# A change to a kernel

A Trainium2 kernel in raw Bass for eight cores. Each change is traced through the code before it is run; then its result is given, and at the end why.

## The inputs

From the reference program:

~~~python
kernel_name = 'mk_hybrid_d1_jaxref_1024_9b812c'
~~~

The reference program's inputs, by name, type and shape, before any split over the cores:

~~~text
L0_attn_a_x: float32 [8, 4096, 1024]
L0_attn_a_Wq: float32 [1024, 1024]
L0_attn_a_bq: float32 [1024]
L0_attn_a_Wk: float32 [1024, 1024]
L0_attn_a_bk: float32 [1024]
L0_attn_a_Wv: float32 [1024, 1024]
L0_attn_a_bv: float32 [1024]
L0_attn_a_Wo: float32 [1024, 1024]
L0_attn_a_bo: float32 [1024]
L0_attn_b_Wq: float32 [1024, 1024]
L0_attn_b_Wk: float32 [1024, 192]
L0_attn_b_Wv: float32 [1024, 192]
L0_attn_b_key_decoder: float32 [32, 16, 3, 2]
L0_attn_b_value_decoder: float32 [16, 192, 64]
L0_attn_b_Wproj: float32 [1024, 1024]
L0_ffn_w1: float32 [1024, 4096]
L0_ffn_b1: float32 [4096]
L0_ffn_w2: float32 [4096, 1024]
L0_ffn_b2: float32 [1024]
~~~

## The kernel

This version passes the check below. Parts that the changes do not touch are left out, as marked.

~~~python
import numpy as np
import ml_dtypes
from contextlib import ExitStack
import concourse.bass as bass
import concourse.mybir as mybir
from concourse.bass_utils import run_bass_kernel_spmd
F32 = mybir.dt.float32
BF16 = mybir.dt.bfloat16
AF = mybir.ActivationFunctionType
ALU = mybir.AluOpType
BFNP = ml_dtypes.bfloat16
D = 1024
S = 4096
NT = 8
NC = 8
H = 16
HD = 64
# ... lines 18 to 31 left out
        E = stack.enter_context
# ... lines 33 to 68 left out
    def sem(self, name):
        if name not in self.sems:
            self.sems[name] = self.stack.enter_context(self.nc.semaphore(name))
        return self.sems[name]
    def wsem(self, i):
        return self.sem(f"w_loaded{i}")
def feat(dram, c0, width=512):
    return dram[:, c0:c0 + width].rearrange("(t p) s -> p t s", p=128)
def chunked(buf, width=512):
    return buf[:, :].rearrange("p (t s) -> p t s", s=width)
def stage_end(k):
    k.stage += 1
    done = k.sem("stage_done")
    nc = k.nc
    nc.tensor.drain().then_inc(done, 1)
    nc.scalar.drain().then_inc(done, 1)
    nc.vector.drain().then_inc(done, 1)
    nc.gpsimd.drain().then_inc(done, 1)
    nc.sync.drain().then_inc(done, 1)
    nc.tensor.wait_ge(done, 5 * k.stage)
    nc.scalar.wait_ge(done, 5 * k.stage)
    nc.vector.wait_ge(done, 5 * k.stage)
    nc.gpsimd.wait_ge(done, 5 * k.stage)
    nc.sync.wait_ge(done, 5 * k.stage)
# ... lines 93 to 101 left out
def load_w(k, i, dst, src):
    k.nc.gpsimd.dma_start(dst, src).then_inc(k.wsem(i), 16)
# ... lines 104 to 145 left out
def kv_pe(k, m):
# ... lines 147 to 156 left out
    def keys(j):
# ... lines 158 to 162 left out
        for half in range(2):
            hs = slice(half * 512, half * 512 + 512)
            for kt in range(NT):
                if j == 0 and half == 0:
                    t.wait_ge(k.wsem(kt), 16)
                t.matmul(pk[:, hs], k.xnt[kt][:, sl],
                         m["wA"][:, kt * D + half * 512:kt * D + half * 512 + 512],
                         start=(kt == 0), stop=False)
            if j == 0 and half == 0:
# ... lines 172 to 174 left out
    def product(c):
        t.wait_ge(k.sem("k_acted"), 8 * (c + 1))
        for tt in range(8):
            j = c * 8 + tt
            for half in range(2):
                ins = t.matmul(m["pks"][half * 32:half * 32 + 1, :], k.ones_c16[:, :],
                               m["kb"][j % NKB][:, half * 512:half * 512 + 512],
                               start=(j == 0), stop=(j == NJT - 1))
        ins.then_inc(k.sem("ks_full"), 1)
        for ft in range(NT):
            for dh in range(2):
# ... lines 186 to 188 left out
                for tt in range(8):
                    j = c * 8 + tt
                    ins = t.matmul(m["pg"][dh][:, :],
# ... lines 192 to 210 left out
    for dh in range(2):
        for et in range(NT):
# ... lines 213 to 215 left out
            pg = m["pg"][n % 2]
            for ft in range(NT):
                t.matmul(pg[:, :], m["wv"][:, ft * D + et * 128:ft * D + et * 128 + 128],
                         m["kb"][ft][:, dh * 512:dh * 512 + 512], start=(ft == 0), stop=False)
            t.matmul(pg[:, :], m["bv16"][:, et * 128:et * 128 + 128],
# ... lines 221 to 225 left out
    for dt in range(NT):
        for oh in range(2):
# ... lines 228 to 230 left out
            for et in range(NT):
                ins = t.matmul(m["pg"][n % 2][:, :], m["xn"][et][:, dt * 128:dt * 128 + 128],
# ... lines 233 to 235 left out
def kv_act(k, m):
    a = k.nc.scalar
    def rstd(j):
# ... lines 239 to 241 left out
        a.drain()
# ... lines 243 to 265 left out
        ins = a.activation(m["kb"][ft][:, :], m["G32"][ft][:, :], AF.Copy)
    ins.then_inc(k.sem("g16_set"), 1)
def kv_dve(k, m):
    v = k.nc.vector
    def stats(j):
# ... lines 271 to 275 left out
        v.drain()
# ... lines 277 to 279 left out
    def apply(j):
# ... lines 281 to 283 left out
        v.drain()
# ... lines 285 to 292 left out
    def add(c):
        for ft in range(NT):
            for dh in range(2):
# ... lines 296 to 298 left out
                if c == 0:
                    v.tensor_copy(m["G32"][ft][:, ds],
                                  m["pg"][dh][:, :]).then_inc(k.sem("g_added"), 1)
                else:
                    v.tensor_tensor(m["G32"][ft][:, ds], m["G32"][ft][:, ds], m["pg"][dh][:, :],
# ... lines 304 to 309 left out
    v.drain().then_inc(k.sem("ones_set"), 1)
# ... lines 311 to 324 left out
    for half in range(2):
        hs = slice(half * 512, half * 512 + 512)
        v.tensor_copy(m["r_ks"][:, hs], m["pks"][half * 32:half * 32 + 1, :])
        ins = v.tensor_single_scalar(m["r_ksz"][:, hs], m["pks"][half * 32:half * 32 + 1, :], 1e-6,
# ... lines 329 to 331 left out
    v.drain()
    for ft in range(0, NT, 2):
        ins = v.tensor_copy(m["kb"][ft][:, :], m["G32"][ft][:, :])
    ins.then_inc(k.sem("g16_set"), 1)
    for dh in range(2):
        for et in range(NT):
            n = dh * NT + et
            v.wait_ge(k.sem("kv_full"), n + 1)
            v.tensor_copy(m["xn"][et][:, dh * 512:dh * 512 + 512],
                          m["pg"][n % 2][:, :]).then_inc(k.sem("kv_copied"), 1)
    for dt in range(NT):
        for oh in range(2):
            n = dt * 2 + oh
            v.wait_ge(k.sem("m_full"), n + 1)
            v.tensor_copy(m["wv"][:, dt * D + oh * 512:dt * D + oh * 512 + 512],
                          m["pg"][n % 2][:, :]).then_inc(k.sem("m_copied"), 1)
# ... lines 348 to 350 left out
def kv(k, m):
    nc = k.nc
    with ExitStack() as pa:
        E = pa.enter_context
# ... lines 355 to 372 left out
        m["ppk"] = [E(nc.psum_tensor(f"ppk{i}", [128, 1024], F32)) for i in range(2)]
        m["ptr"] = E(nc.psum_tensor("ptr", [128, 1024], BF16))
        m["pg"] = [E(nc.psum_tensor(f"pg_{i}", [128, 512], F32)) for i in range(2)]
        m["pks"] = E(nc.psum_tensor("pks", [33, 512], F32))
# ... lines 377 to 382 left out
    stage_end(k)
def mln_pe(k, i, xs, xsq, pmean, psq, square, n):
    t = k.nc.tensor
    if i > 0:
        t.wait_ge(k.sem("fln_var"), i)
    t.wait_ge(k.sem(square), n)
    for f in range(NT):
        t.matmul(pmean[:, :], k.mean_w[:, :], xs[f], start=(f == 0), stop=(f == NT - 1))
    for f in range(NT):
        ins = t.matmul(psq[:, :], k.mean_w[:, :], xsq[:, f * 512:(f + 1) * 512],
                       start=(f == 0), stop=(f == NT - 1))
    ins.then_inc(k.sem("fln_sums"), 1)
def mln_stats_act(k, i, m):
    a = k.nc.scalar
    a.wait_ge(k.sem("fln_sums"), i + 1)
    if i % 8 > 0:
        a.wait_ge(k.sem("fln_done"), i)
    a.activation(m["mean"][:, :], m["pmean"][:, :], AF.Copy)
    a.activation(m["var"][:, :], m["pmean"][:, :], AF.Square).then_inc(k.sem("fln_mean"), 1)
def mln_rstd_act(k, i, m):
    a = k.nc.scalar
    a.wait_ge(k.sem("fln_var"), i + 1)
    a.activation(m["var"][:, :], m["var"][:, :], AF.Ln)
    a.drain()
    a.activation(m["rstd"][:, :], m["var"][:, :], AF.Exp, scale=-0.5).then_inc(k.sem("fln_rstd"), 1)
def mln_var_dve(k, i, m):
    v = k.nc.vector
    v.wait_ge(k.sem("fln_mean"), i + 1 - 8 * (i >= 16))
    v.scalar_tensor_tensor(m["var"][:, :], m["psq"][:, :], EPS, m["var"][:, :],
                           op0=ALU.add, op1=ALU.subtract).then_inc(k.sem("fln_var"), 1)
def mln_apply(v, k, m, xf, c0, f0, n):
    xo = k.xnt_all[:, :].rearrange("p (t s) -> p t s", s=S)[:, f0:f0 + n, c0:c0 + 512]
    v.tensor_tensor(xo, chunked(xf)[:, f0:f0 + n, :],
                    m["mean"][:, None, :].broadcast_to([128, n, 512]), ALU.subtract)
    v.drain()
    return v.tensor_tensor(xo, xo, m["rstd"][:, None, :].broadcast_to([128, n, 512]), ALU.mult)
def mln_piece_dve(k, i, m, xf, c0, f0, n):
    v = k.nc.vector
    if f0 == 0:
        v.wait_ge(k.sem("fln_rstd"), i + 1)
    ins = mln_apply(v, k, m, xf, c0, f0, n)
    if f0 + n == NT:
        ins.then_inc(k.sem("fln_done"), 1)
def mln_tiles(k, E, tag):
    nc = k.nc
    m = {n: E(nc.sbuf_tensor(f"{tag}_{n}", [128, 512], F32)) for n in ("mean", "var", "rstd")}
# ... lines 429 to 435 stand in the diff
    for ch in range(8):
        b = ch % 2
        if ch >= 2:
            q.wait_ge(k.sem(f"res_out{b}"), 16 * (ch // 2))
            q.wait_ge(k.sem("fln_done"), ch - 1)
        q.dma_start(chunked(m["xf"][b]), feat(k.xT, ch * 512)).then_inc(k.sem(f"res_in{b}"), 16)
        if ch > 0:
# ... lines 443 to 448 stand in the diff
    q.wait_ge(k.sem("res_out1"), 64)
def ctx_pe(k, m):
    t = k.nc.tensor
    def queries(ch, o0, o1):
        for ot in range(o0, o1):
            n = ch * NT + ot
            if n >= 3:
                t.wait_ge(k.sem("q_acted"), n - 2)
            for kt in range(NT):
                if n == 0:
                    t.wait_ge(k.wsem(kt), 32)
                ins = t.matmul(m["ppq"][n % 3][:, :],
                               m["wA"][:, kt * D + ot * 128:kt * D + ot * 128 + 128],
                               k.xnt[kt][:, ch * 512:ch * 512 + 512],
                               start=(kt == 0), stop=(kt == NT - 1))
            ins.then_inc(k.sem("q_full"), 1)
    def sums(ch):
        mln_pe(k, ch, [k.xnt[f][:, ch * 512:ch * 512 + 512] for f in range(NT)],
               m["xsq"], m["pmean"], m["psq"], "c_square", NT * (ch + 1))
    queries(0, 0, 8)
    for ch in range(8):
        if ch + 1 < 8:
            queries(ch + 1, 0, 3)
# ... lines 472 to 483 left out
        for ot in range(NT):
# ... lines 485 to 492 left out
def ctx_act(k, m):
    a = k.nc.scalar
    def queries(ch, o0, o1):
        for ot in range(o0, o1):
# ... lines 497 to 502 left out
            a.drain()
# ... lines 504 to 507 left out
    for ch in range(8):
# ... lines 509 to 522 left out
        a.drain()
        a.activation(m["rz"][:, :], m["rz"][:, :], AF.Exp, scale=-1.0).then_inc(k.sem("z_recip"), 1)
        for ot in range(NT):
            os_ = slice(ot * 512, ot * 512 + 512)
            a.wait_ge(k.sem("x1_summed"), ch * NT + ot + 1)
            a.activation(k.xnt[ot][:, ch * 512:ch * 512 + 512], m["xf"][ch % 2][:, os_], AF.Copy)
            a.activation(m["xsq"][:, os_], m["xf"][ch % 2][:, os_],
                         AF.Square).then_inc(k.sem("c_square"), 1)
def ctx_dve(k, m):
# ... lines 532 to 542 left out
    v.drain().then_inc(k.sem("bq_set"), 1)
    for ot in range(NT):
        query(0, ot)
    for ch in range(8):
        b = ch % 2
        for ot in range(NT):
# ... lines 549 to 552 left out
            if ot >= 4 and ch > 0:
                mln_piece_dve(k, ch - 1, m, m["xf"][1 - b], (ch - 1) * 512, ot - 4, 1)
        v.wait_ge(k.sem(f"res_in{b}"), 16 * (ch // 2 + 1))
        v.wait_ge(k.sem("z_recip"), ch + 1)
        for ot in range(NT):
# ... lines 558 to 560 left out
            v.tensor_tensor(m["ot"][n % 2][:, :], m["ppo"][n % 2][:, :], m["rz"][:, :],
                            ALU.mult).then_inc(k.sem("o_scaled"), 1)
            v.drain()
            v.scalar_tensor_tensor(m["xf"][b][:, osl], m["ot"][n % 2][:, :], m["boc"][:, ot:ot + 1],
                                   m["xf"][b][:, osl], op0=ALU.add,
                                   op1=ALU.add).then_inc(k.sem("x1_summed"), 1)
            if ch > 0 and ot % 2 == 0:
                mln_piece_dve(k, ch - 1, m, m["xf"][1 - b], (ch - 1) * 512, 4 + ot // 2, 1)
    mln_var_dve(k, 7, m)
    mln_piece_dve(k, 7, m, m["xf"][1], 7 * 512, 0, 8)
def ctx_pool(k, m):
    for b in range(8):
        k.nc.gpsimd.wait_ge(k.sem("x1_summed"), 7 * b + 2)
        cast_w2(k, b)
def ctx(k, m, ring):
    nc = k.nc
    with ExitStack() as pb:
        E = pb.enter_context
        m["qch"] = [E(nc.sbuf_tensor(f"qch{i}", [128, NT * 512], BF16)) for i in range(2)]
        m["xf"] = [E(nc.sbuf_tensor(f"p1_xf{i}", [128, NT * 512], F32)) for i in range(2)]
        m["xsq"] = E(nc.sbuf_tensor("p1_xsq", [128, NT * 512], BF16))
        m["u"] = [E(nc.sbuf_tensor(f"qu{i}", [128, 512], F32)) for i in range(2)]
        m["e"] = [E(nc.sbuf_tensor(f"qe{i}", [128, 512], BF16)) for i in range(2)]
        m["ot"] = [E(nc.sbuf_tensor(f"ot{i}", [128, 512], F32)) for i in range(2)]
        m["rz"] = E(nc.sbuf_tensor("p1_rz", [128, 512], F32))
        for n in ("bqc", "boc", "nbq", "bq1"):
            m[n] = E(nc.sbuf_tensor(f"p1_{n}", [128, NT], F32))
        m.update(mln_tiles(k, E, "p1"))
        m["ppq"] = [E(nc.psum_tensor(f"ppq{i}", [128, 512], F32)) for i in range(3)]
# ... lines 590 to 597 stand in the diff
def linear_attention(k, ring):
    nc = k.nc
    with ExitStack() as outer:
        E = outer.enter_context
        m = {
            "wA": E(nc.sbuf_tensor("wA", [128, NT * D], BF16)),
            "wv": E(nc.sbuf_tensor("wv", [128, NT * D], BF16)),
            "ksb": E(nc.sbuf_tensor("ksb", [128, NT * 128], BF16)),
        }
        kv(k, m)
# ... lines 608 to 613 stand in the diff
        self.i, self.m, self.xsq, self.square, self.stores = i, m, xsq, square, stores
def tail_over(eng, k, tail):
    eng.wait_ge(k.sem("fln_done"), tail.i + 1)
    for name, n in tail.stores.items():
        eng.wait_ge(k.sem(name), n)
def ring_start(k, ring, r):
    q = k.nc.sync
    if r == 0:
        q.wait_ge(k.sem("w1_cast"), 16 * 8)
    for n in range(NB):
        q.dma_start(ring[n][:, :], k.w1b[:, n * 4096:n * 4096 + 4096]
# ... lines 625 to 645 stand in the diff
    for C in range(4):
        n = r * 4 + C
        if C > 0:
            g.wait_ge(k.sem("ff_out"), 64 * n)
# ... lines 650 to 660 stand in the diff
def ff_pe(k, m, r, tail):
    t = k.nc.tensor
    pph, pyo, ring, h = m["pph"], m["pyo"], m["ring"], m["h"]
    def ln_sums(i):
        c0 = i * HALF
        t.wait_ge(k.sem("fln_cast"), i + 1)
        t.wait_ge(k.sem("fln_var"), 8 + i)
        for f in range(NT):
            t.matmul(m["pmean"][:, :], k.mean_w[:, :], k.xnt[f][:, c0:c0 + HALF],
                     start=(f == 0), stop=(f == NT - 1))
        t.wait_ge(k.sem("fln_square"), i + 1)
        for f in range(NT):
            ins = t.matmul(m["psq"][:, :], k.mean_w[:, :], m["xsq"][:, f * HALF:(f + 1) * HALF],
                           start=(f == 0), stop=(f == NT - 1))
        ins.then_inc(k.sem("fln_sums"), 1)
# ... lines 676 to 682 stand in the diff
            for half in range(2):
                u = ((r * 4 + C) * NJ + jt) * 2 + half
                c0 = C * 1024 + half * HALF
                if u >= 3:
                    t.wait_ge(k.sem("h_acted"), u - 2)
                for kt in range(NT):
                    ws = (jt % 4) * D + kt * 128
                    ins = t.matmul(pph[u % 3][:, :], w[:, ws:ws + 128],
                                   k.xnt[kt][:, c0:c0 + HALF],
                                   start=(kt == 0), stop=(kt == NT - 1))
                ins.then_inc(k.sem("pph_full"), 1)
# ... lines 694 to 723 stand in the diff
    def ln_rstd(i):
        a.wait_ge(k.sem("fln_var"), 8 + i + 1)
        a.activation(m["var"][:, :], m["var"][:, :], AF.Ln)
        a.drain()
        a.activation(m["rstd"][:, :], m["var"][:, :], AF.Exp,
                     scale=-0.5).then_inc(k.sem("fln_rstd"), 1)
    for C in range(4):
        for jt in range(NJ):
            if C == 0 and jt == 0:
                mln_stats_act(k, tail.i, tail.m)
            if C == 0 and jt == 1:
                mln_rstd_act(k, tail.i, tail.m)
# ... lines 736 to 757 stand in the diff
        c0 = i * HALF
        hs = (i % 2) * HALF
        for f in range(NT):
# ... lines 761 to 767 stand in the diff
        v.tensor_copy(m["mean"][:, :], m["pmean"][:, :])
        v.drain()
        v.tensor_tensor(m["rstd"][:, :], m["mean"][:, :], m["mean"][:, :], ALU.mult)
        v.drain()
        v.scalar_tensor_tensor(m["var"][:, :], m["psq"][:, :], EPS, m["rstd"][:, :],
                               op0=ALU.add, op1=ALU.subtract).then_inc(k.sem("fln_var"), 1)
        for f in range(NT):
# ... lines 775 to 780 stand in the diff
            ins = v.tensor_tensor(k.xnt[f][:, c0:c0 + HALF], k.xnt[f][:, c0:c0 + HALF],
# ... lines 782 to 803 stand in the diff
                                      offset=end - (NB - i) * 8192) for i in range(NB)]
def ff(k, r, src, dst, ring, tail):
    nc = k.nc
    with ExitStack() as p:
        E = p.enter_context
        m = {
            "ring": ring,
            "h": E(nc.sbuf_tensor(f"f{r}h", [128, NJ * 1024], BF16)),
            "xf": E(nc.sbuf_tensor(f"f{r}xf", [128, NT * 1024], F32)),
            "pmean": E(nc.psum_tensor(f"f{r}pmean", [128, 512], F32)),
            "psq": E(nc.psum_tensor(f"f{r}psq", [128, 512], F32)),
            "pph": [E(nc.psum_tensor(f"f{r}pph{i}", [128, 512], F32)) for i in range(3)],
            "pyo": [E(nc.psum_tensor(f"f{r}pyo{i}", [128, 512], F32)) for i in range(2)],
        }
        if r == 0:
            m["xsq"] = E(nc.sbuf_tensor("fxsq", [128, NT * HALF], BF16))
            m["mean"] = E(nc.sbuf_tensor("fmean", [128, HALF], F32))
            m["var"] = E(nc.sbuf_tensor("fvar", [128, HALF], F32))
            m["rstd"] = E(nc.sbuf_tensor("frstd", [128, HALF], F32))
        ff_sp(k, m, r)
        ff_pool(k, m, r, src, dst, tail)
# ... lines 825 to 831 stand in the diff
    return {
        "wz": k.at("wz", NT * 2 * VR, BF16, 0),
        "wqp": k.at("wqp", NT * D, BF16, wz),
        "kp": [k.at(f"kp{i}", D, BF16, wz + wqp + i * 2048) for i in range(2)],
        "kn": [k.at(f"kn{i}", D, BF16, wz + wqp + (2 + i) * 2048) for i in range(2)],
        "vdec": [k.at(f"vdec{i}", D, BF16, wz + wqp + (4 + i) * 2048) for i in range(2)],
    }
def zq_load_pool(k, m):
    g = k.nc.gpsimd
    g.wait_ge(k.sem("py_full"), 64)
    g.dma_start(m["wz"][:, :].rearrange("p (t c) -> p t c", c=2 * VR),
                k.di["Wz"][:, :].rearrange("(t p) c -> p t c", p=128)).then_inc(k.sem("wz_in"), 16)
    for h in range(2):
        hs = slice(h * 512, h * 512 + 512)
        g.dma_start(m["wqp"][:, :].rearrange("p (t c) -> p t c", c=D)[:, :, hs],
                    k.di["Wqb_perm"][:, hs].rearrange("(t p) c -> p t c", p=128)
                    ).then_inc(k.sem(f"wqp_in{h}"), 16)
    for i in range(2):
        rs = slice(i * 128, i * 128 + 128)
# ... lines 851 to 858 stand in the diff
def both(q, a, b, src, p, sem, cs=slice(0, S)):
    q.dma_start(a[:, cs], src[p * 128:p * 128 + 128, cs]).then_inc(sem, 16)
    for i in range(4):
        r = p * 128 + (i ^ 1) * 32
        q.dma_start(b[i * 32:i * 32 + 32, cs], src[r:r + 32, cs]).then_inc(sem, 16)
def first_columns_sp(k, m):
    q = k.nc.sync
    q.wait_ge(k.sem("k_out0"), 16)
    both(q, m["kA0"], m["kB0"], k.kraw, 0, k.sem("kraw_first0"), slice(0, 512))
    q.wait_ge(k.sem("q_out0"), 16)
    both(q, m["qA0"], m["qB0"], k.qraw, 0, k.sem("qraw_first0"), slice(0, 512))
    q.wait_ge(k.sem("v_out0"), 16)
    q.dma_start(m["vp0"][:, :], k.vscr[0:1, :, 0:4 * 192].rearrange("o p c -> p (o c)")
# ... lines 872 to 877 stand in the diff
        b = ch % 2
        q.wait_ge(k.sem("zq_dve"), ch * 7 + 3)
        q.wait_ge(k.sem("zq_act"), ch * 7 + 3)
        q.dma_start(feat(k.qraw, ch * 512), chunked(m["qst"][b])).then_inc(k.sem(f"q_out{b}"), 16)
        q.wait_ge(k.sem("zq_dve"), ch * 7 + 5)
        q.wait_ge(k.sem("zq_act"), ch * 7 + 5)
        q.dma_start(feat(k.kraw, ch * 512), chunked(m["kst"][b])).then_inc(k.sem(f"k_out{b}"), 16)
        q.wait_ge(k.sem("zq_dve"), ch * 7 + 7)
        q.wait_ge(k.sem("zq_act"), ch * 7 + 7)
        q.dma_start(k.vscr[:, :, ch * 768:ch * 768 + 768].rearrange("r p c -> p r c"),
                    m["vst"][b][:, :].rearrange("p (r c) -> p r c", c=768)
                    ).then_inc(k.sem(f"v_out{b}"), 16)
        if ch == 2:
            first_columns_sp(k, m)
    for b in range(2):
        q.wait_ge(k.sem(f"q_out{b}"), 64)
        q.wait_ge(k.sem(f"k_out{b}"), 64)
        q.wait_ge(k.sem(f"v_out{b}"), 64)
    q.wait_ge(k.sem("rope_in"), 32)
def zq_pe(k, m):
    t = k.nc.tensor
# ... lines 899 to 908 stand in the diff
            if i != 1:
                ps = group(ch * NG + i // 2)
            for kt in range(NT):
                ws = kt * 2 * VR + i * 128
                ins = t.matmul(ps[:, (i % 2) * 512:(i % 2) * 512 + 512], m["wz"][:, ws:ws + 128],
                               k.xnt[kt][:, cols], start=(kt == 0), stop=(kt == NT - 1))
            if i > 0:
                ins.then_inc(k.sem("zq_full"), 1)
        for ot in range(NT):
            if ch == 0 and ot % 4 == 0:
                t.wait_ge(k.sem(f"wqp_in{ot // 4}"), 16)
            if ot % 2 == 0:
                ps = group(ch * NG + 2 + ot // 2)
            for kt in range(NT):
                ws = kt * D + ot * 128
                ins = t.matmul(ps[:, (ot % 2) * 512:(ot % 2) * 512 + 512], m["wqp"][:, ws:ws + 128],
                               k.xnt[kt][:, cols], start=(kt == 0), stop=(kt == NT - 1))
            if ot % 2 == 1:
                ins.then_inc(k.sem("zq_full"), 1)
        if ch == 0:
            t.wait_ge(k.sem("b16_set"), 1)
        t.wait_ge(k.sem("zq_dve"), ch * 7 + 1)
        t.wait_ge(k.sem("zq_act"), ch * 7 + 1)
        for p in range(NT):
# ... lines 933 to 935 left out
            half = ps[:, (p % 2) * 512:(p % 2) * 512 + 512]
            t.matmul(half, m["b16"][0][:, ps_], zt[:, 0:512], start=True, stop=False)
            ins = t.matmul(half, m["b16"][1][:, ps_], zt[:, 512:1024], start=False, stop=True)
            if p % 2 == 1:
                ins.then_inc(k.sem("zq_full"), 1)
        for tt in range(4):
            ps = group(ch * NG + 10 + tt)
            for half in range(2):
                hs = slice(half * 512, half * 512 + 512)
                t.matmul(ps[:, hs], zt[:, 512 + tt * 128:512 + tt * 128 + 128],
                         m["vdec"][0][:, hs], start=True, stop=False)
                ins = t.matmul(ps[:, hs], zt[:, 1024 + tt * 128:1024 + tt * 128 + 128],
                               m["vdec"][1][:, hs], start=False, stop=True)
            ins.then_inc(k.sem("zq_full"), 1)
def zq_out(m, G):
    ch, i = divmod(G, NG)
    b = ch % 2
    ps = m["pg"][G % 4]
    if i == 0:
        return m["zt"][b][:, 0:1024], ps[:, :]
    if i == 1:
        return m["zt"][b][:, 1024:1536], ps[:, 0:512]
    if i < 6:
        return m["qst"][b][:, (i - 2) * 1024:(i - 1) * 1024], ps[:, :]
    if i < 10:
        return m["kst"][b][:, (i - 6) * 1024:(i - 5) * 1024], ps[:, :]
    tt = i - 10
    return (m["vst5"][b][:, :, tt, 0:3:2, :],
# ... lines 964 to 969 stand in the diff
            a.wait_ge(k.sem(("q_out", "k_out", "v_out")[i // 4] + str(ch % 2)), 16 * (ch // 2))
        if G == 11:
            a.wait_ge(k.sem("vones_set"), 1)
        out, src = zq_out(m, G)
        a.wait_ge(k.sem("zq_full"), G + 1)
# ... lines 975 to 980 stand in the diff
            v.wait_ge(k.sem(("q_out", "k_out", "v_out")[i // 4] + str(ch % 2)), 16 * (ch // 2))
        if G == 10:
            v.wait_ge(k.sem("vones_set"), 1)
        out, src = zq_out(m, G)
        v.wait_ge(k.sem("zq_full"), G + 1)
        v.tensor_copy(out, src).then_inc(k.sem("zq_dve"), 1)
        if G == 2:
            v.wait_ge(k.sem("dec_in"), 16 * 6)
            v.tensor_tensor(m["b16"][0][:, :], m["kp"][0][:, :], m["kn"][0][:, :], ALU.subtract)
            v.tensor_tensor(m["b16"][1][:, :], m["kp"][1][:, :], m["kn"][1][:, :],
                            ALU.subtract).then_inc(k.sem("b16_set"), 1)
def zq(k, m):
    nc = k.nc
    with ExitStack() as bb:
        E = bb.enter_context
        m["b16"] = [E(nc.sbuf_tensor(f"b16_{i}", [128, D], BF16)) for i in range(2)]
        m["zt"] = [E(nc.sbuf_tensor(f"zt{i}", [128, 3 * 512], BF16)) for i in range(2)]
        m["qst"] = [E(nc.sbuf_tensor(f"qst{i}", [128, NT * 512], BF16)) for i in range(2)]
# ... lines 999 to 1005 stand in the diff
        zq_act(k, m)
        zq_dve(k, m)
    stage_end(k)
TILES = [(c, t) for c in range(8) for t in range(4 * c + 4)]
NTL = len(TILES)
def first_col(c, t):
    return max(0, 128 * (t - 4 * c))
def masked(c, t):
    return t >= 4 * c
PARTS = [(0, 512), (512, 1536), (1536, S)]
def first_part(c):
    return 0 if c == 0 else 1 if c < 3 else 2
def attn_pe(k, m):
    t_ = k.nc.tensor
    def scores(g):
        p, i = divmod(g, NTL)
        c, t = TILES[i]
        c0 = first_col(c, t)
        ps, kr, qr = m["psc"][g % 2], m["kr"][p % 2], m["qr"][p % 2]
        tsl = slice(t * 128, t * 128 + 128)
        qs = slice(c * 512 + c0, c * 512 + 512)
        if t == 0 and p == 0:
            t_.wait_ge(k.sem("k_roped"), first_part(c) + 1)
# ... lines 1029 to 1034 left out
        t_.matmul(ps[:, c0:512], kr[0:64, tsl], qr[0:64, qs],
                  start=True, stop=True, tile_position=(0, 0))
        t_.matmul(ps[:, 512 + c0:1024], kr[64:128, tsl], qr[64:128, qs],
                  start=True, stop=True, tile_position=(64, 0)).then_inc(k.sem("s_full"), 1)
    def values(g):
        p, i = divmod(g, NTL)
# ... lines 1041 to 1044 left out
        c0 = first_col(c, t)
# ... lines 1046 to 1056 left out
        t_.matmul(pa[:, c0:512], vp[:, t * 192:t * 192 + 128], eb[:, c0:512],
                  start=(t == 0), stop=(t == 4 * c + 3))
        t_.matmul(pb[:, c0:512], vp[:, t * 192 + 64:t * 192 + 192], eb[:, 512 + c0:1024],
# ... lines 1060 to 1068 left out
def attn_act(k, m):
    a = k.nc.scalar
    for g in range(8 * NTL):
        c, t = TILES[g % NTL]
        c0 = first_col(c, t)
# ... lines 1074 to 1078 left out
        a.activation(eb[:, :, c0:512], ps[:, :, c0:512], AF.Exp,
                     scale=0.125).then_inc(k.sem("e_done"), 1)
def rope(v, dst, xa, xb, cosr, sinr, cs):
    v.tensor_tensor(xa[:, cs], xa[:, cs], cosr[:, cs], ALU.mult)
    v.tensor_tensor(xb[:, cs], xb[:, cs], sinr[:, cs], ALU.mult)
    v.drain()
    return v.tensor_tensor(dst[:, cs], xa[:, cs], xb[:, cs], ALU.add)
def attn_dve(k, m):
# ... lines 1087 to 1093 left out
    def finish(tail):
        p, c = divmod(tail, 8)
# ... lines 1096 to 1098 left out
        v.drain()
# ... lines 1100 to 1103 left out
        v.drain()
        v.reciprocal(den[:, :], den[:, :])
        v.drain()
# ... lines 1107 to 1109 left out
    for i, (c0, c1) in enumerate(PARTS):
        n = "0" if i == 0 else ""
        cs = slice(c0, c1)
# ... lines 1113 to 1118 left out
    for tail in range(64):
        finish(tail)
        p, c = divmod(tail, 8)
# ... lines 1122 to 1127 left out
def proj_first_sp(k, m):
# ... lines 1129 to 1131 left out
    q.dma_start(chunked(m["xf0"]), feat(k.scr2, 0)).then_inc(k.sem("p_res_in0"), 16)
    for ch in range(2):
        q.wait_ge(k.sem(f"y_out{ch}"), 16 * 29)
        q.dma_start(chunked(m["yb"][ch]), feat(k.yscr, ch * 512)).then_inc(k.sem(f"yb_in{ch}"), 16)
def attn_sp(k, m):
    q = k.nc.sync
    def values(p, sem, t0=0, t1=32):
# ... lines 1139 to 1141 left out
    for i, (c0, c1) in enumerate(PARTS):
        if i > 0:
            both(q, m["kA"], m["kB"], k.kraw, 0, k.sem(f"kraw_first{i}"), slice(c0, c1))
            both(q, m["qA"], m["qB"], k.qraw, 0, k.sem(f"qraw_first{i}"), slice(c0, c1))
# ... lines 1146 to 1154 left out
    for tail in range(64):
        p, c = divmod(tail, 8)
# ... lines 1157 to 1172 left out
def attn_pool(k, m):
    g = k.nc.gpsimd
    for n in range(8 * NTL):
        p, i = divmod(n, NTL)
        c, t = TILES[i]
        if p == 1 and t == 0:
            load_w(k, c, m["wpr"][c][:, :], k.di["Wproj"][c * 128:(c + 1) * 128, :])
        if masked(c, t):
            c0 = first_col(c, t)
            eb = m["expb"][n % 4][:, :].rearrange("p (h s) -> p h s", h=2)[:, :, c0:c0 + 128]
            g.wait_ge(k.sem("e_done"), n + 1)
            g.affine_select(eb, eb, [[0, 2], [1, 128]], ALU.is_ge, 0.0, base=0,
                            channel_multiplier=-1).then_inc(k.sem("masked"), 1)
def attn(k, m):
    nc = k.nc
    with ExitStack() as rp:
        E = rp.enter_context
        m["kr"] = [E(nc.sbuf_tensor(f"kr{i}", [128, S], BF16)) for i in range(2)]
        m["qr"] = [E(nc.sbuf_tensor(f"qr{i}", [128, S], BF16)) for i in range(2)]
        m["vp"] = [E(nc.sbuf_tensor(f"vp{i}", [128, 32 * 192], BF16)) for i in range(2)]
        m["expb"] = [E(nc.sbuf_tensor(f"expb{i}", [128, 1024], BF16)) for i in range(4)]
        m["den"] = E(nc.sbuf_tensor("den", [128, 512], F32))
        m["yf"] = E(nc.sbuf_tensor("yf", [128, 512], F32))
        m["yst"] = [E(nc.sbuf_tensor(f"yst{i}", [128, 512], BF16)) for i in range(2)]
        m["psc"] = [E(nc.psum_tensor(f"psc{i}", [128, 1024], F32)) for i in range(2)]
        m["pys"] = [[E(nc.psum_tensor(f"py{s_}{h_}", [128, 512], F32)) for h_ in range(2)]
                    for s_ in range(2)]
        attn_pe(k, m)
        attn_act(k, m)
        attn_dve(k, m)
# ... lines 1203 to 1209 stand in the diff
        q.dma_start(chunked(m["yb"][ch % 2]), feat(k.yscr, ch * 512)).then_inc(k.sem(f"yb_in{ch % 2}"), 16)
    def load_x(ch):
        b = ch % 3
        if ch >= 3:
            q.wait_ge(k.sem(f"x3_out{b}"), 16 * (ch // 3))
            q.wait_ge(k.sem("fln_done"), 16 + ch - 2)
        q.dma_start(chunked(m["xf"][b]), feat(k.scr2, ch * 512)).then_inc(k.sem(f"p_res_in{b}"), 16)
    load_x(1)
    load_x(2)
    for ch in range(8):
        if 2 <= ch + 1 < 8:
# ... lines 1221 to 1226 stand in the diff
def proj_pe(k, m):
    t = k.nc.tensor
    def sums(ch):
        mln_pe(k, 16 + ch, [k.xnt[f][:, ch * 512:ch * 512 + 512] for f in range(NT)],
               m["xsq"][ch % 2], m["pmean"], m["psq"], "p_square", NT * (ch + 1))
    for t_ in range(NT):
        t.wait_ge(k.wsem(t_), k.wloads[t_])
    for ch in range(8):
        t.wait_ge(k.sem(f"yb_in{ch % 2}"), 16 * (ch // 2 + 1))
        for ot in range(NT):
            n = ch * NT + ot
            if n >= 4:
                t.wait_ge(k.sem("x3_summed"), n - 3)
            for kt in range(NT):
                ins = t.matmul(m["pr"][ot % 4][:, :], m["wpr"][kt][:, ot * 128:ot * 128 + 128],
                               m["yb"][ch % 2][:, kt * 512:kt * 512 + 512],
                               start=(kt == 0), stop=(kt == NT - 1))
            ins.then_inc(k.sem("p_full"), 1)
            if ch > 0 and ot == 3:
                sums(ch - 1)
def proj_act(k, m):
    a = k.nc.scalar
    for ch in range(8):
        xs = m["xsq"][ch % 2]
        for ot in range(NT):
# ... lines 1252 to 1256 left out
            a.wait_ge(k.sem("x3_summed"), ch * NT + ot + 1)
            a.activation(k.xnt[ot][:, ch * 512:ch * 512 + 512], m["xf"][ch % 3][:, os_], AF.Copy)
            a.activation(xs[:, os_], m["xf"][ch % 3][:, os_],
                         AF.Square).then_inc(k.sem("p_square"), 1)
def proj_dve(k, m):
    v = k.nc.vector
    def piece(i, f0, n):
        mln_piece_dve(k, 16 + i, m, m["xf"][i % 3], i * 512, f0, n)
    for ch in range(8):
        b = ch % 3
        for ot in range(NT):
            osl = slice(ot * 512, ot * 512 + 512)
            if ot == 0:
                v.wait_ge(k.sem(f"p_res_in{b}"), 16 * (ch // 3 + 1))
            v.wait_ge(k.sem("p_full"), ch * NT + ot + 1)
            v.tensor_tensor(m["xf"][b][:, osl], m["pr"][ot % 4][:, :], m["xf"][b][:, osl],
                            ALU.add).then_inc(k.sem("x3_summed"), 1)
            if ch > 1 and ot < 2:
                piece(ch - 2, 6 + ot, 1)
            if ch > 0 and ot == 4:
                mln_var_dve(k, 16 + ch - 1, m)
            if ch > 0 and ot >= 5:
                piece(ch - 1, (ot - 5) * 2, 2)
    piece(6, 6, 2)
    mln_var_dve(k, 16 + 7, m)
    piece(7, 0, 8)
def proj(k, wpr, ring, first):
    nc = k.nc
    with ExitStack() as p3:
        E = p3.enter_context
        m = {
            "wpr": wpr,
            "yb": first["yb"],
            "xf": [first["xf0"]] + [E(nc.sbuf_tensor(f"p3_xf{i}", [128, NT * 512], F32))
                                    for i in (1, 2)],
            "xsq": [E(nc.sbuf_tensor(f"p3_xsq{i}", [128, NT * 512], BF16)) for i in range(2)],
# ... lines 1293 to 1300 stand in the diff
    return Tail(23, m, m["xsq"][1], "p_square", {"x3_out0": 48, "x3_out1": 48, "x3_out2": 32})
def softmax_attention(k, wpr, first):
    nc = k.nc
    with ExitStack() as outer:
        E = outer.enter_context
        m = {
            "cosr": E(nc.sbuf_tensor("cosr", [128, S], BF16)),
            "sinr": E(nc.sbuf_tensor("sinr", [128, S], BF16)),
        }
        m.update(k.zq_w)
        for i, n in enumerate(("kA", "kB", "qA", "qB")):
            m[n] = k.at(n, S, BF16, i * 8192)
            m[n + "0"] = k.at(n + "0", 512, BF16, 2 * ZQ_W + i * 1024)
        m["vp0"] = k.at("vp0", 4 * 192, BF16, 2 * ZQ_W + 4 * 1024)
        zq(k, m)
        m["wpr"] = wpr
        m["first"] = first
        attn(k, m)
def build_program():
    nc = bass.Bass("TRN2", target_bir_lowering=False)
    with ExitStack() as stack:
        k = Kern(nc, stack)
        ring = ff_ring(k, 0)
        k.zq_w = zq_weights(k)
        tail = linear_attention(k, ring)
        ff(k, 0, k.scr1, k.scr2, ring, tail)
        with ExitStack() as second:
# ... lines 1328 to 1335 left out
            ring = ff_ring(k, 1)
            tail = proj(k, wpr, ring, first)
        ff(k, 1, k.scr3, k.outT, ring, tail)
    return nc
def _host_prep(inputs):
# ... lines 1341 to 1387 left out
    half = HD // 2
    freq = 1.0 / 10000.0 ** (np.arange(half, dtype=np.float32) / half)
# ... lines 1390 to 1407 left out
~~~

## The check

Each version is built for the chip and then run in the instruction-level simulator with its race detector on. The run must end, and the outputs must be finite and agree with the reference within bounds. A version can fail by a data race, a semaphore race, a deadlock, NaN or inf, wrong values, a read of memory that it has not written, or a refusal by the build. The simulator fills memory that was never written with NaN and refuses most reads of bytes that still belong to an earlier tile.

## Change 1, to the kernel above

~~~diff
--- before.py
+++ after.py
@@ -429,7 +429,7 @@
     m["pmean"] = E(nc.psum_tensor(f"{tag}_pmean", [128, 512], F32))
     m["psq"] = E(nc.psum_tensor(f"{tag}_psq", [128, 512], F32))
     return m
-def ctx_sp(k, m):
+def ctx_sp(k, m, ring):
     q = k.nc.sync
     q.dma_start(m["bqc"][:, :], k.di["bqc"][:, :]).then_inc(k.sem("bqo_in"), 16)
     q.dma_start(m["boc"][:, :], k.di["boc"][:, :]).then_inc(k.sem("bqo_in"), 16)
@@ -443,6 +443,8 @@
             q.wait_ge(k.sem("x1_summed"), NT * ch)
             q.dma_start(feat(k.scr1, (ch - 1) * 512), chunked(m["xf"][1 - b])
                         ).then_inc(k.sem(f"res_out{1 - b}"), 16)
+        if ch == 6:
+            ring_start(k, ring, 0)
     q.wait_ge(k.sem("x1_summed"), NT * 8)
     q.dma_start(feat(k.scr1, 7 * 512), chunked(m["xf"][1])).then_inc(k.sem("res_out1"), 16)
     q.wait_ge(k.sem("res_out0"), 64)
@@ -590,8 +592,7 @@
         m["ppo"] = [E(nc.psum_tensor(f"ppo{i}", [128, 512], F32)) for i in range(2)]
         m["pz"] = E(nc.psum_tensor("pz", [128, 512], F32))
         ctx_pool(k, m)
-        ctx_sp(k, m)
-        ring_start(k, ring, 0)
+        ctx_sp(k, m, ring)
         ctx_pe(k, m)
         ctx_act(k, m)
         ctx_dve(k, m)
@@ -608,6 +609,7 @@
         ctx(k, m, ring)
     return Tail(7, m, m["xsq"], "c_square", {"res_out0": 64, "res_out1": 64})
 NB = 4
+NBLK = 24
 HALF = 512
 class Tail:
     def __init__(self, i, m, xsq, square, stores):
@@ -625,21 +627,21 @@
                     ).then_inc(k.sem(f"blk_in{n}"), 16)
 def ff_sp(k, m, r):
     q = k.nc.sync
-    for n in range(NB, 64):
-        b = n % 16
+    for n in range(NB, 4 * NBLK):
+        b = n % NBLK
         src = k.w1b if b < 8 else k.w2b
         if r == 0 and n == 8:
             q.wait_ge(k.sem("w2_cast"), 16 * 8)
-        C, o = divmod(n - NB, 16)
+        C, o = divmod(n - NB, NBLK)
         if o < 8:
             q.wait_ge(k.sem("pph_full"), ((r * 4 + C) * 8 + o + 1) * 8)
         else:
-            q.wait_ge(k.sem("py_full"), ((r * 4 + C) * 8 + o - 7) * 2)
+            q.wait_ge(k.sem("py_full"), (r * 4 + C) * 16 + o - 7)
         q.dma_start(m["ring"][n % NB][:, :],
                     src[:, (b % 8) * 4096:(b % 8) * 4096 + 4096]
                     ).then_inc(k.sem(f"blk_in{n % NB}"), 16)
     for i in range(NB):
-        q.wait_ge(k.sem(f"blk_in{i}"), 16 * (r + 1) * 64 // NB)
+        q.wait_ge(k.sem(f"blk_in{i}"), 16 * (r + 1) * 4 * NBLK // NB)
 def ff_pool(k, m, r, src, dst, tail):
     g = k.nc.gpsimd
     tail_over(g, k, tail)
@@ -650,11 +652,13 @@
             if r == 0:
                 g.wait_ge(k.sem("fln_done"), 8 + 2 * C)
         g.dma_start(chunked(m["xf"], 1024), feat(src, C * 1024, 1024)).then_inc(k.sem("ff_res_in"), 16)
-        for o in range(0, NT, 2):
-            g.wait_ge(k.sem("y_summed"), 16 * n + 2 * o + 4)
-            rows = dst[o * 128:o * 128 + 256, C * 1024:C * 1024 + 1024]
+        for i in range(4):
+            half, o = i // 2, i % 2 * 4
+            g.wait_ge(k.sem("y_summed"), 16 * n + 4 * i + 4)
+            rows = dst[o * 128:o * 128 + 512, C * 1024 + half * HALF:C * 1024 + half * HALF + HALF]
             g.dma_start(rows.rearrange("(t p) s -> p t s", p=128),
-                        chunked(m["xf"], 1024)[:, o:o + 2, :]).then_inc(k.sem("ff_out"), 16)
+                        chunked(m["xf"], 1024)[:, o:o + 4, half * HALF:half * HALF + HALF]
+                        ).then_inc(k.sem("ff_out"), 16)
     if r == 0:
         zq_load_pool(k, k.zq_w)
     g.wait_ge(k.sem("ff_out"), 64 * 4 * (r + 1))
@@ -676,7 +680,7 @@
     for C in range(4):
         t.wait_ge(k.sem("fln_done"), r * 16 + 2 * C + 2)
         for jt in range(NJ):
-            n = r * 64 + C * 16 + jt // 4
+            n = (r * 4 + C) * NBLK + jt // 4
             if jt % 4 == 0:
                 t.wait_ge(k.sem(f"blk_in{n % NB}"), 16 * (n // NB + 1))
             w = ring[n % NB]
@@ -694,30 +698,31 @@
             if C == 0 and jt == 0:
                 mln_pe(k, tail.i, [k.xnt[f][:, 7 * 512:8 * 512] for f in range(NT)], tail.xsq,
                        tail.m["pmean"], tail.m["psq"], tail.square, NT * 8)
-            if r == 0 and C > 0 and jt in (7, 15):
-                ln_sums((C - 1) * 2 + jt // 8)
+            if r == 0 and C > 0 and jt == 7:
+                ln_sums(C * 2 - 1)
         t.wait_ge(k.sem("h_acted"), (r * 4 + C + 1) * NJ * 2)
-        for ot in range(NT):
-            n = r * 64 + C * 16 + 8 + ot
-            t.wait_ge(k.sem(f"blk_in{n % NB}"), 16 * (n // NB + 1))
-            w = ring[n % NB]
-            for half in range(2):
-                u = ((r * 4 + C) * NT + ot) * 2 + half
+        for half in range(2):
+            for ot in range(NT):
+                n = (r * 4 + C) * NBLK + 8 + half * NT + ot
+                t.wait_ge(k.sem(f"blk_in{n % NB}"), 16 * (n // NB + 1))
+                w = ring[n % NB]
+                u = (r * 4 + C) * 2 * NT + half * NT + ot
                 if u >= 2:
                     t.wait_ge(k.sem("y_summed"), u - 1)
                 for jt in range(NJ):
                     hs = jt * 1024 + half * HALF
-                    ins = t.matmul(pyo[half][:, :], w[:, jt * 128:jt * 128 + 128],
+                    ins = t.matmul(pyo[ot % 2][:, :], w[:, jt * 128:jt * 128 + 128],
                                    h[:, hs:hs + HALF], start=(jt == 0), stop=(jt == NJ - 1))
                 ins.then_inc(k.sem("py_full"), 1)
+                if r == 0 and half == 1 and ot == 2:
+                    ln_sums(C * 2)
     if r == 0:
-        ln_sums(6)
         ln_sums(7)
 def ff_act(k, m, r, tail):
     a = k.nc.scalar
     def ln_square(i):
         xs = chunked(m["xf"], 1024)[:, :, (i % 2) * HALF:(i % 2) * HALF + HALF]
-        a.wait_ge(k.sem("y_summed"), (i // 2 * NT + NT) * 2)
+        a.wait_ge(k.sem("y_summed"), (i + 1) * NT)
         if i > 0:
             a.wait_ge(k.sem("fln_sums"), 8 + i)
         a.activation(chunked(m["xsq"]), xs, AF.Square).then_inc(k.sem("fln_square"), 1)
@@ -736,22 +741,21 @@
             if C == 0 and jt == 8:
                 tail_over(a, k, tail)
             if r == 0 and C > 0 and jt == 2:
-                ln_square((C - 1) * 2)
+                ln_square(C * 2 - 1)
             if r == 0 and C > 0 and jt == 10:
-                ln_rstd((C - 1) * 2)
-                ln_square((C - 1) * 2 + 1)
-            if r == 0 and C > 0 and jt == 18:
-                ln_rstd((C - 1) * 2 + 1)
+                ln_rstd(C * 2 - 1)
             for half in range(2):
                 u = ((r * 4 + C) * NJ + jt) * 2 + half
                 hs = jt * 1024 + half * HALF
                 a.wait_ge(k.sem("pph_full"), u + 1)
                 a.activation(m["h"][:, hs:hs + HALF], m["pph"][u % 3][:, :], AF.Gelu,
                              bias=k.b1_s[:, jt:jt + 1]).then_inc(k.sem("h_acted"), 1)
+        if r == 0:
+            ln_square(C * 2)
+            ln_rstd(C * 2)
     if r == 0:
-        for i in (6, 7):
-            ln_square(i)
-            ln_rstd(i)
+        ln_square(7)
+        ln_rstd(7)
 def ff_dve(k, m, r):
     v = k.nc.vector
     def ln_cast(i):
@@ -761,7 +765,7 @@
             ins = v.tensor_copy(k.xnt[f][:, c0:c0 + HALF],
                                 m["xf"][:, f * 1024 + hs:f * 1024 + hs + HALF])
         ins.then_inc(k.sem("fln_cast"), 1)
-    def ln_norm(i):
+    def ln_centre(i):
         c0 = i * HALF
         hs = (i % 2) * HALF
         v.wait_ge(k.sem("fln_sums"), 8 + i + 1)
@@ -775,6 +779,8 @@
             v.tensor_tensor(k.xnt[f][:, c0:c0 + HALF],
                             m["xf"][:, f * 1024 + hs:f * 1024 + hs + HALF], m["mean"][:, :],
                             ALU.subtract)
+    def ln_scale(i):
+        c0 = i * HALF
         v.wait_ge(k.sem("fln_rstd"), 8 + i + 1)
         v.drain()
         for f in range(NT):
@@ -782,22 +788,26 @@
                                   m["rstd"][:, :], ALU.mult)
         ins.then_inc(k.sem("fln_done"), 1)
     for C in range(4):
-        for ot in range(NT):
-            for half in range(2):
-                u = ((r * 4 + C) * NT + ot) * 2 + half
+        for half in range(2):
+            for ot in range(NT):
+                u = (r * 4 + C) * 2 * NT + half * NT + ot
                 xs = slice(ot * 1024 + half * HALF, ot * 1024 + half * HALF + HALF)
                 if ot == 0 and half == 0:
                     v.wait_ge(k.sem("ff_res_in"), 16 * (r * 4 + C + 1))
                 v.wait_ge(k.sem("py_full"), u + 1)
-                v.scalar_tensor_tensor(m["xf"][:, xs], m["pyo"][half][:, :],
+                v.scalar_tensor_tensor(m["xf"][:, xs], m["pyo"][ot % 2][:, :],
                                        k.b2_s[:, ot:ot + 1], m["xf"][:, xs], op0=ALU.add,
                                        op1=ALU.add).then_inc(k.sem("y_summed"), 1)
+                if r == 0 and half == 1 and ot == 3:
+                    ln_centre(C * 2)
+                if r == 0 and half == 1 and ot == 4:
+                    ln_scale(C * 2)
+            if r == 0:
+                v.drain()
+                ln_cast(C * 2 + half)
         if r == 0:
-            v.drain()
-            ln_cast(C * 2)
-            ln_cast(C * 2 + 1)
-            ln_norm(C * 2)
-            ln_norm(C * 2 + 1)
+            ln_centre(C * 2 + 1)
+            ln_scale(C * 2 + 1)
 def ff_ring(k, r):
     end = k.nc.sbuf_usable_end // 32 * 32
     return [k.nc.alloc_sbuf_tensor_at(f"f{r}ring{i}", [128, 4096], BF16,
@@ -825,7 +835,8 @@
         ff_pe(k, m, r, tail)
         ff_act(k, m, r, tail)
         ff_dve(k, m, r)
-    stage_end(k)
+    if r == 1:
+        stage_end(k)
 NG = 14
 def zq_weights(k):
     wz, wqp = NT * 2 * VR * 2, NT * D * 2
@@ -851,8 +862,13 @@
         g.dma_start(m["kp"][i][:, :], k.di["KDpos"][rs, :]).then_inc(k.sem("dec_in"), 16)
         g.dma_start(m["kn"][i][:, :], k.di["KDneg"][rs, :]).then_inc(k.sem("dec_in"), 16)
         g.dma_start(m["vdec"][i][:, :], k.di["Vdec"][rs, :]).then_inc(k.sem("dec_in"), 16)
+def ff_over(eng, k):
+    eng.wait_ge(k.sem("py_full"), 64)
+    eng.wait_ge(k.sem("fln_done"), 16)
+    eng.wait_ge(k.sem("ff_out"), 64 * 4)
 def zq_pool(k, m):
     g = k.nc.gpsimd
+    ff_over(g, k)
     for b in range(2):
         g.memset(m["vst5"][b][:, :, :, 1:2, :], 1.0)
     g.drain().then_inc(k.sem("vones_set"), 1)
@@ -872,6 +888,7 @@
                 ).then_inc(k.sem("vp_first"), 16)
 def zq_sp(k, m):
     q = k.nc.sync
+    ff_over(q, k)
     q.dma_start(m["cosr"][:, :], k.di["COSR"][:, :]).then_inc(k.sem("rope_in"), 16)
     q.dma_start(m["sinr"][:, :], k.di["SINR"][:, :]).then_inc(k.sem("rope_in"), 16)
     for ch in range(8):
@@ -899,10 +916,13 @@
     def group(G):
         if G >= 4:
             t.wait_ge(k.sem("zq_act" if G % 2 else "zq_dve"), (G - 4) // 2 + 1)
+        if G == 3:
+            t.wait_ge(k.sem("fln_var"), 16)
         return m["pg"][G % 4]
     for ch in range(8):
         cols = slice(ch * 512, ch * 512 + 512)
         zt = m["zt"][ch % 2]
+        t.wait_ge(k.sem("fln_done"), 8 + ch + 1)
         if ch == 0:
             t.wait_ge(k.sem("wz_in"), 16)
         for i in range(3):
@@ -964,6 +984,7 @@
             ps[:, :].rearrange("p (r h d) -> p r h d", h=2, d=64))
 def zq_act(k, m):
     a = k.nc.scalar
+    ff_over(a, k)
     for G in range(1, 8 * NG, 2):
         ch, i = divmod(G, NG)
         if ch >= 2 and i in (3, 7, 11):
@@ -975,6 +996,7 @@
         a.activation(out, src, AF.Copy).then_inc(k.sem("zq_act"), 1)
 def zq_dve(k, m):
     v = k.nc.vector
+    ff_over(v, k)
     for G in range(0, 8 * NG, 2):
         ch, i = divmod(G, NG)
         if ch >= 2 and i in (2, 6, 10):
@@ -999,7 +1021,8 @@
         m["kst"] = [E(nc.sbuf_tensor(f"kst{i}", [128, NT * 512], BF16)) for i in range(2)]
         m["vst"] = [E(nc.sbuf_tensor(f"vst{i}", [128, 8 * 768], BF16)) for i in range(2)]
         m["vst5"] = [w[:, :].rearrange("p (r t g d) -> p r t g d", r=8, t=4, g=3) for w in m["vst"]]
-        m["pg"] = [E(nc.psum_tensor(f"pg{i}", [128, 1024], F32)) for i in range(4)]
+        pg = [E(nc.psum_tensor(f"pg{i}", [128, 1024], F32)) for i in range(4)]
+        m["pg"] = pg[1:] + pg[:1]
         zq_pool(k, m)
         zq_sp(k, m)
         zq_pe(k, m)
@@ -1203,7 +1226,7 @@
         attn_sp(k, m)
         attn_pool(k, m)
     stage_end(k)
-def proj_sp(k, m):
+def proj_sp(k, m, ring):
     q = k.nc.sync
     def load_y(ch):
         q.wait_ge(k.sem("p_full"), NT * (ch - 1))
@@ -1221,6 +1244,8 @@
             load_y(ch + 1)
         if 3 <= ch + 1 < 8:
             load_x(ch + 1)
+        if ch == 6:
+            ring_start(k, ring, 1)
         q.wait_ge(k.sem("x3_summed"), NT * (ch + 1))
         q.dma_start(feat(k.scr3, ch * 512), chunked(m["xf"][ch % 3])
                     ).then_inc(k.sem(f"x3_out{ch % 3}"), 16)
@@ -1293,8 +1318,7 @@
         }
         m.update(mln_tiles(k, E, "p3"))
         m["pr"] = [E(nc.psum_tensor(f"pr{i}", [128, 512], F32)) for i in range(4)]
-        proj_sp(k, m)
-        ring_start(k, ring, 1)
+        proj_sp(k, m, ring)
         proj_pe(k, m)
         proj_act(k, m)
         proj_dve(k, m)
~~~

### Trace

1. Hunks in order.
- `ctx_sp` takes `ring`; `ring_start(k, ring, 0)` moves from after `ctx_sp` into its loop at `ch == 6`.
- `NBLK = 24` blocks per C: 8 of w1, then w2 twice. This touches `ff_sp`, the PE's block index and the `blk_in` totals.
- `ff_pool` stores per half, four row tiles at a time.
- `ff_pe`, `ff_dve` go half-major; `pyo[ot % 2]`; `ln_sums` moves.
- `ff_act` moves `ln_square`/`ln_rstd`; DVE's `ln_norm` splits into `ln_centre` and `ln_scale`.
- `ff` with r = 0 loses `stage_end`; `ff_over` gates zq on Pool, SP, ACT, DVE; the PE gets `fln_done`, `fln_var` waits; `pg` is rotated.
- `proj_sp` takes `ring`; `ring_start(k, ring, 1)` at `ch == 6`.

2. Early `ring_start`, r = 0. Does the ring overlap live ctx tiles? The ring is the top 32 KiB. Ctx tiles: wA 16, wv 16, ksb 2, qch 16, xf 32, xsq 8, u 4, e 2, ot 4, rz 2, mean/var/rstd 6: 108 KiB plus four 32-byte columns. The ff tiles, live beside the same ring, are h 64, xf 32, xsq 8, statistics 6: 110 KiB from the same base. The ctx stack therefore ends below the ring. Kv tiles are separated by its `stage_end`. The `w1_cast` wait travels with the call. Its increments are in left-out lines, but `ctx_pool` issues only `cast_w2`, so they do not hang on later sync work in ctx.

3. Early `ring_start`, r = 1. Proj's printed stack is xf 32, xsq 16, statistics 6 = 54 KiB; wpr 16, yb 16, xf0 16 make 102 KiB. Their addresses are in left-out lines and are not guessed. Attention's tiles are behind `stage_end`. Nothing printed puts a live operand in the ring.

4. Ring arithmetic. n = 4 reuses block 0: o = 0 waits `pph_full` 8, the 4 jt × 2 halves of block 0. n = 12 reuses block 8: o = 8 waits `py_full` 1. n = 27 reuses block 23: o = 23 waits 16. n = 28 reuses block 24: C = 1, o = 0 waits 72, and C = 0 ends at 64. Last, n = 95 reuses 91: C = 3, o = 19 waits 48 + 12 = 60, where block 91 has half 1, ot 3, u = 59. Source for b = 8..15 and 16..23 is w2b columns 0..7 both times, matching `8 + half * NT + ot`. Each slot gets 24 loads, and `16 * 4 * 24 / 4` = 384 agrees. For r = 1 the PE starts at n = 96, slot 0, waiting 16 × 25, the increment of `ring_start(…, 1)`. Each reload follows a matmul that waited for the previous load, so no two loads of one slot share a count in flight.

5. Outputs. i = 0 waits `16n + 4` (half 0, ot 0..3), i = 1 waits 8, i = 2 waits 12 (half 1, ot 0..3), i = 3 waits 16. DVE increments in exactly that half-major order. Rows are 512 × 512 and the SBUF slice is `[128, 4, 512]`; shapes agree. Four stores still give 64 per C. The refill of `xf` waits `ff_out` 64n and, for r = 0, `fln_done` 8 + 2C: `ln_scale(2C - 1)` is then done, so the centre and square reads of `xf` are too.

6. `pyo`. u = 2 waits `y_summed` 1, the read of u = 0. Parity of u equals parity of ot since each C has 16. DVE reads `pyo[ot % 2]` under `py_full` u + 1. Closed.

7. Can the LN interleave deadlock? C = 0: DVE finishes half 0, drains, `ln_cast(0)` gives `fln_cast` 1. ACT after its gelus runs `ln_square(0)` at `y_summed` 8. PE after half 1, ot 2 does `ln_sums(0)`, waiting `fln_cast` 1, `fln_var` 8 (the tail's) and `fln_square` 1. It goes on to ot 3. DVE after summing ot 3 takes `fln_sums` 9, gives `fln_var` 9; ACT's `ln_rstd(0)` gives 9; DVE sums ot 4, which the PE may issue because ot 2 is summed, then scales.
Then `ln_cast(1)`, and `ln_centre(1)` blocks DVE on `fln_sums` 10. PE supplies it at C = 1, jt 7, after ACT's `ln_square(1)` at jt 2, which needs `y_summed` 16 and `fln_sums` 9, both met. ACT's `ln_rstd(1)` at jt 10 follows `fln_var` 10. The PE's start-of-C waits, `fln_done` 2C + 2, reach only 8, the tail's total. A middle trip, C = 2, shifts these by two. Last: `ln_sums(7)` after the loop, `ln_square(7)` at `y_summed` 64 and `fln_sums` 15. No cycle.

8. Are the shared statistics safe? `pmean`/`psq` are overwritten only after `fln_var` 8 + i. `xsq` is rewritten after `fln_sums` 8 + i. `ln_centre` overwrites cast `xnt` only after `fln_sums`, on the last psq matmul; the Trainium skill's TensorE page says matmuls complete in program order, so the mean matmuls have read it. `mean`, `var` and `rstd` are next written after `ln_scale`, which waited `fln_rstd`. Reads after DVE writes: half 0 of `xf` is drained before the cast, half 1 by the drain before `ln_cast(2C + 1)`, and `ln_scale` drains before reading `xnt`.

9. Removed `stage_end`: which hazards remain into zq? h and ring reads end at `py_full` 64; ring loads precede those matmuls through `blk_in`; `xf` stores end at `ff_out` 256; `xsq`, statistics and `xnt` end at `fln_done` 16 (8 tail + 8 here), which follows PE's sums and ACT's rstd. All four SBUF-writing queues carry `ff_over`. Pool's weight loads over h wait `py_full` 64 already. PE reads `wz` under `wz_in`, and `xnt` chunk ch under `fln_done` 9 + ch.

10. PSUM banks. In allocation order ff has pmean 0, psq 1, pph 2–4, pyo 5–6. Rotated, group 0 is banks 2–3, group 1 is 4–5, group 2 is 6–7, group 3 is 0–1. Pph reads ended at `h_acted` 256, waited by PE. Is u = 63's DVE read of bank 6 ordered? PE's `y_summed` wait reaches only 62, but `ln_sums(7)` waits `fln_cast` 8, which DVE issues after all 64 sums and a drain. Group 3 waits `fln_var` 16, after the last pmean and psq reads, so the collision that the PSUM page warns of cannot arise. That wait needs only DVE's centre, whose inputs PE has already issued: no deadlock.

11. Weighing. The riskiest new access is zq's PE writing banks 4–6 with no barrier, closed by `fln_cast` 8; next, banks 0–1, closed by `t.wait_ge(k.sem("fln_var"), 16)`. The residue is unprinted placement of wpr, yb and xf0 against the early ring load. No printed line fails; a pass is forecast.

Verdict before the run: it passes the check (chance of passing: 85 in 100).

### Result

The version failed with a data race.

~~~text
PsumBankConflict: PSUM bank conflict (core 0): DVE READ(pr1) and the earlier PE WRITE(f1pph1) both use PSUM bank 3, partitions 0-31, and nothing orders them: the earlier instruction is PE instruction #13320 and engine DVE is only synchronized with PE instructions through #13296.
Prior Instruction I-26589 :  PE Matmult out=[dt.float32@f1pph1_set:[[512, 128], [1, 512]]] in=[dt.bfloat16@xnt_set+28672:[[32768, 128], [1, 512]], dt.bfloat16@f1ring0_25068_set+896:[[4096, 128], [1, 128]]] start_tensor_calc=False stop_tensor_calc=True tile_size=(128, 128) tile_position=(0, 0)  update:S[pph_full]++1
Current Instruction I-26323 : DVE TensorTensor out=[dt.float32@p3_xf1_set+2560:[[4096, 128], [1, 512]]] in=[dt.float32@pr1_set:[[512, 128], [1, 512]], dt.float32@p3_xf1_set+2560:[[4096, 128], [1, 512]]] op=AluOpType.add  update:S[x3_summed]++1
~~~

## Trying a fix

DVE reads `pr1` for `p3_xf1` at +2560: ch 7, ot 5, `x3_summed` 62. #13296 closes that product; products 6 and 7 plus `f1pph1`'s eight matmuls reach #13320. `proj_pe` waits at most 60, and `u = 256` starts in bank 3 because `h_acted` 254 is already met. Formerly `blk_in` carried the edge: `ring_start` followed `x3_summed` 64. Moving it to `ch == 6` leaves only 48. The `p_square` 64 wait in `mln_pe` comes after `f1pph1` and `f1pph2` are written. The PE must wait for all 64 sums before its first `pph` write. A wait in `ff_pe` supplies this and keeps the early load. The ctx move dropped the matching `x1_summed` 64 edge; its query reads are likely covered by left-out waits, but it is restored too.

~~~diff
--- before.py
+++ after.py
@@ -678,4 +678,5 @@
                            start=(f == 0), stop=(f == NT - 1))
         ins.then_inc(k.sem("fln_sums"), 1)
+    t.wait_ge(k.sem("x3_summed" if r else "x1_summed"), NT * 8)
     for C in range(4):
         t.wait_ge(k.sem("fln_done"), r * 16 + 2 * C + 2)
~~~

Every `pr` read precedes `x3_summed` 64, so `f1pph1` and `f1pph2` can no longer overtake one. Both counts total 8 × 8. DVE reaches them with products and chunk-6 sums that the PE has already issued; the chunk-7 sums are needed only afterwards, so no cycle appears. The early loads stay. What remains is the second ff pass, not yet run to its end, and unprinted placements beside its ring. A pass is likely. Chance of passing: 88 in 100.

The patched version passed the check.

The pass confirms the missing order between `proj` and the second `ff`; the patched version was not run on a chip. It cures the fault with more order than needed: `f1pph1` needs `x3_summed` 62 and `f1pph2` needs 63, not "all 64 sums". What puts `u = 256` in bank 3 is `256 % 3 == 1`; the met `h_acted` 254 only means that its wait holds nothing back. "Leaves only 48" is true of the direct wait, but `fln_done` 21 carries 50. The `x1_summed` wait rests on a guess about left-out query lines and was not tested alone.

## Why change 1 failed

The rule, from the message and the Trainium skill's PSUM page, is that engines sharing a bank and quadrant must be ordered. Before the change, the SP queue's `x3_summed` 64 wait stood ahead of the ring load, and that load's semaphore passed the order to PE. The change put the load ahead of that wait, and PE's own `x3_summed` waits end at 60. Bank 5 (`pr3`, `pyo0`) stays safe through `mln_pe`. On a chip, overlap raises a collision, and an early matmul overwrites an unread sum, so it can be harmed; that is not run.

The trace in hindsight. No step checked the PSUM banks at PE's entry into `ff` with r = 1. Step 3 treated the second early `ring_start` as a question of SBUF space only. Step 4 came closest: it noted that PE waits 16 × 25 on slot 0, "the increment of `ring_start(…, 1)`", but never asked which SP waits used to stand before that load.

Step 6 closed `pyo` from u = 2 alone without trying u = 64, where `y_summed` 63 is a leftover of round 0; its result holds, but through `p_square`. Step 10 checked banks only from `ff` to `zq`; the same comparison of `pr` (banks 2–5) with `pph` (2–4) shows the gap in printed lines. Step 11 therefore named the wrong riskiest access, and its "No printed line fails" was false.

To carry over. When a DMA load is moved earlier on its queue, list every wait it used to stand behind and every engine that drew an order from its completion semaphore, then check the PSUM banks reused across that stage boundary with the first unit's real wait values.
